# A change to a kernel

A Trainium2 kernel in raw Bass. Each change is traced through the code before it is run; then its result is given, and at the end why.

## The kernel

This version passes the check below. Parts that the changes do not touch are left out, as marked.

~~~python
from contextlib import ExitStack
import concourse.bass as bass
from concourse import mybir
ALU = mybir.AluOpType
ACT = mybir.ActivationFunctionType
AX = mybir.AxisListType.X
F32 = mybir.dt.float32
BF16 = mybir.dt.bfloat16
I32 = mybir.dt.int32
P = 128
NODES = 125
BIG = float(2.0 ** 100)
# ... lines 13 to 15 left out
KT = 4
GE = KT * P
def ds(start, n):
    return bass.ds(start, n)
def loop(eng, lo, hi, step=1):
    return eng.bass.Fori(lo, hi, step, engines=(eng.engine,), hint_back_edge=True)
def wait(eng, sem, value):
# ... lines 23 to 33 stand in the diff
    def __call__(self, ins):
        self.n += 1
        ins.then_inc(self.sem, 1)
        self.eng.wait_ge(self.sem, self.base + self.n)
    def mark(self, ins):
        self.n += 1
        ins.then_inc(self.sem, 1)
    def sync(self):
        self.eng.wait_ge(self.sem, self.base + self.n)
    def loop(self, hi, step, per, body):
        assert hi % step == 0
        before = self.base + self.n
        with loop(self.eng, 0, hi - step + 1, step) as i0:
            self.base, self.n = i0 * per + before, 0
            body(i0, step)
            self.eng.sem_inc(self.tick, 1)
            assert self.n == per * step, (self.n, per)
        self.base, self.n = before + hi * per, 0
BLOCK_BACK = 4
def blocks_from(eng, table, i0, n, top):
    _, v = eng.bass.values_load_multi_w_load_instructions(
        table[0:1, ds(i0 + BLOCK_LEAD - BLOCK_BACK, n + BLOCK_BACK)], engines=(eng.engine,), min_val=0, max_val=top,
# ... lines 56 to 69 stand in the diff
            link.base, link.n = (i0 - UNROLL) * PER_GROUP + before, 0
        steps(i0, UNROLL, lambda u: (True,) * 4)
# ... lines 72 to 79 stand in the diff
    R = relT.shape[1]
    NB = N // NODES
    assert NB * NODES == N and NODES <= P and NB % 10 == 0 and NB <= 64
    PS = 125
    ES = E // PS
    CUTS = [0, ES * 2 // 25, ES * 6 // 25, ES * 11 // 25, ES * 18 // 25, ES]
    HIDDEN = ES * 23 // 25
# ... lines 87 to 89 left out
    T1 = NG * KT
    MIN_ROUNDS = -(-(-(-E // GE)) // UNROLL)
    NGD = -(-(-(-E // GE)) // 8) * 8
# ... lines 93 to 100 stand in the diff
    PC = KC // 4
    RING = 4
    K_HIST = 2 * (RC // 3)
    HISTS = (TD - 8) // (2 * RC - K_HIST) // 8 * 8
    AB = 2 * NB + 2
    with ExitStack() as ctx:
        def sb(name, shape, dt=F32):
            return ctx.enter_context(nc.sbuf_tensor(name, shape, dt))
        def sem(name):
# ... lines 110 to 116 stand in the diff
        ident_f = sb("ident_f", [P, P])
        ident_b = sb("ident_b", [P, P], BF16)
        x0 = sb("x0", [P, NB, C])
        p12 = sb("p12", [P, 2 * R])
# ... lines 121 to 124 left out
        rel_dst = sb("rel_dst", [P, NGD, KT])
# ... lines 126 to 128 left out
        const_rdy = sem("const_rdy")
        rec_e = sb("rec_e", [P, T1, 4], I32)
# ... lines 131 to 134 left out
        tick = sem("tick")
        staged = [sem(f"staged{h}") for h in range(2)]
        scattered = [sem(f"scattered{h}") for h in range(2)]
        def stage_scatter(sp, b, h):
            wait(sp, scattered[h], b * 256)
            t0 = b * 32 + h * 16
            sp.dma_start(stage_row[:, h, :], row[:, ds(t0, 16)]).then_inc(staged[h], 16)
# ... lines 142 to 148 stand in the diff
                    in_=stage_rec[:, h, j, :], in_offset=None).then_inc(scattered[h], 16)
        with ExitStack() as ph:
            def sb1(name, shape, dt=F32):
                return ph.enter_context(nc.sbuf_tensor(name, shape, dt))
            def ps1(name, shape, dt=F32):
                return ph.enter_context(nc.psum_tensor(name, shape, dt))
            def sem1(name):
                return ph.enter_context(nc.semaphore(name))
# ... lines 157 to 212 left out
            hot_rdy, hot_used = sem1("hot_rdy"), sem1("hot_used")
# ... lines 214 to 354 left out
            def _(dve):
                link = Chain(dve, dv, dtick1)
                def block_of(to, nodes):
                    link(dve.tensor_scalar(to, nodes, 2.0 ** 14 / NODES, 64.0, ALU.mult, ALU.add))
                    link(dve.tensor_scalar(to, to, 14, None, ALU.logical_shift_right))
# ... lines 360 to 468 left out
                dve.sem_inc(lim_rdy, 1)
# ... lines 470 to 473 left out
                def hots(t, j):
                    wait(dve, hot_used, t - 7)
                    dve.tensor_scalar(lo_hot[:, j, :], iota_b[:, 0:P], lo_t[:, ds(t, 1)], None, ALU.is_equal)
                    dve.tensor_scalar(hi_hot[:, j, :], iota_b[:, 0:64], hi_t[:, ds(t, 1)], None, ALU.is_equal
                                      ).then_inc(hot_rdy, 1)
# ... lines 479 to 491 left out
                link(dve.scalar_tensor_tensor(out=rel_dst[:], in0=win_f[:].unsqueeze(2).broadcast_to([P, NGD, KT]),
                                              scalar=-float(NODES), in1=dst_t[:], op0=ALU.mult, op1=ALU.add))
                dve.wait_ge(hot_used, TD)
# ... lines 495 to 500 stand in the diff
        acc = sb("acc", [P, NB, C + 1])
        m_run = sb("m_run", [P, NB])
        inv = sb("inv", [P, NB])
        a_split = sb("a_split", [P, NB, 3, R], BF16)
        cuts4 = [(b, min(b + 4, NB)) for b in range(0, NB, 4)]
        half_cut = cuts4[len(cuts4) // 2][0]
        class Project:
            def __init__(self, ph, tag, src, rhs, k, cols, ready):
                self.src, self.rhs, self.k, self.cols, self.ready = src, rhs, k, cols, ready
                self.turned = ph.enter_context(nc.sbuf_tensor(f"turned_{tag}", [P, 2, 4, P], F32))
                self.ps_e = ph.enter_context(nc.psum_tensor(f"ps_e_{tag}", [P, 2, 4, P], F32))
                self.ps_a = ph.enter_context(nc.psum_tensor(f"ps_a_{tag}", [P, 2, 4, P], F32))
                self.turned_rdy, self.copied, self.made, self.taken = (
                    ph.enter_context(nc.semaphore(f"{n}_{tag}")) for n in ("turned_rdy", "copied", "made", "taken"))
            def tensor(self, pe):
                def product(i, lo, hi):
                    pe.wait_ge(self.copied, i + 1)
                    wait(pe, self.taken, i - 1)
                    for b in range(lo, hi):
                        mm = pe.matmul(self.ps_a[:, i % 2, b - lo, 0:self.cols], lhsT=self.turned[0:self.k, i % 2, b - lo, :],
                                       rhs=self.rhs[0:self.k, 0:self.cols], start=True, stop=True)
                    mm.then_inc(self.made, 1)
                for i, (lo, hi) in enumerate(cuts4):
                    pe.wait_ge(self.ready, 1 if hi <= half_cut else 2)
                    wait(pe, self.copied, i - 1)
                    for b in range(lo, hi):
                        mm = pe.transpose(self.ps_e[0:self.k, i % 2, b - lo, :], self.src[:, b, 0:self.k], ident_f[:])
                    mm.then_inc(self.turned_rdy, 1)
                    if i:
                        product(i - 1, *cuts4[i - 1])
                product(len(cuts4) - 1, *cuts4[-1])
            def scalar(self, act, take=None, then={}):
                for i, (lo, hi) in enumerate(cuts4):
                    if i in then:
                        then[i]()
                    act.wait_ge(self.turned_rdy, i + 1)
                    wait(act, self.made, i - 1)
                    act.activation(self.turned[0:self.k, i % 2, 0:hi - lo, :], self.ps_e[0:self.k, i % 2, 0:hi - lo, :],
                                   ACT.Copy).then_inc(self.copied, 1)
                    if take and i:
                        self.take(act, take, i - 1)
                if take:
                    self.take(act, take, len(cuts4) - 1)
            def take(self, eng, take, i):
                lo, hi = cuts4[i]
                eng.wait_ge(self.made, i + 1)
                take(lo, hi, self.ps_a[:, i % 2, 0:hi - lo, 0:self.cols]).then_inc(self.taken, 1)
        class Tables:
# ... lines 549 to 555 stand in the diff
            def scalar(self, act, then={}):
                self.project.scalar(act, lambda lo, hi, ps: act.activation(self.a_all[:, lo:hi, :], ps, ACT.Copy), then)
# ... lines 558 to 569 stand in the diff
                    sp.dma_start(tab_d[self.hop][lo * NODES:hi * NODES].rearrange("(b p) w -> p b w", p=NODES),
                                 tab[0:NODES, lo:hi, :]
                                 ).then_inc(self.tab_st, 16)
                sp.wait_ge(self.tab_st, 32)
        with ExitStack() as ph:
            def sb2(name, shape, dt=F32):
                return ph.enter_context(nc.sbuf_tensor(name, shape, dt))
            def sem2(name):
                return ph.enter_context(nc.semaphore(name))
# ... lines 579 to 587 left out
            ps_p = ph.enter_context(nc.psum_tensor("ps_p", [P, 3, 128], F32))
            rows_rdy = sem2("rows_rdy")
# ... lines 590 to 606 left out
            def _(pe):
# ... lines 608 to 610 left out
                pe.matmul(ps_p[C:C + 1, 2, 0:R], lhsT=fcb[:], rhs=rel[:], start=True, stop=True).then_inc(p_rdy, 1)
# ... lines 612 to 676 left out
        halves = ((0, half_cut), (half_cut, NB))
# ... lines 678 to 694 left out
        for hop in range(2):
            with ExitStack() as ph:
                def sbh(name, shape, dt=F32):
                    return ph.enter_context(nc.sbuf_tensor(f"{name}_{hop}", shape, dt))
                def psh(name, shape, dt=F32):
                    return ph.enter_context(nc.psum_tensor(f"{name}_{hop}", shape, dt))
                def semh(name):
                    return ph.enter_context(nc.semaphore(f"{name}_{hop}"))
                if hop:
                    with ExitStack() as st:
                        rows_rdy, dvt = semh("rows_rdy"), semh("dvt")
                        tables = Tables(st, hop, rows_rdy)
                        with nc.Block() as block:
# ... lines 708 to 715 left out
                            def _(dve):
                                link = Chain(dve, dvt)
                                for n, (lo, hi) in enumerate(halves):
                                    finish(dve, link, n + 1, lo, hi)
                                    dve.sem_inc(rows_rdy, 1)
# ... lines 721 to 724 left out
                            def _(sp):
                                tables.sync(sp)
                stage_idx = sbh("stage_idx", [P, 2, 16], I32)
# ... lines 728 to 756 stand in the diff
                    return eng.value_load(n_extra[0:1, 0:1], min_val=0, max_val=NG // UNROLL - MIN_ROUNDS) + MIN_ROUNDS
                with nc.Block() as block:
                    @block.sync
                    def _(sp):
                        def half(it, h):
# ... lines 762 to 782 stand in the diff
                                        out=rows[:, h * 4 + g, k, :], out_offset=None, in_=tab_d[hop],
                                        in_offset=bass.IndirectOffsetOnAxis(ap=stage_idx[:, h, j:j + 1], axis=0)
                                    ).then_inc(landed[h * 4 + g], 16)
                        pool_n = live(pool)
                        for h in range(2):
                            half(0, h)
                        with loop(pool, 1, pool_n) as it:
                            for h in range(2):
# ... lines 791 to 809 stand in the diff
                            wait(pe, lower_rdy, g)
                            for k in range(KT):
                                mm = pe.transpose(ps_hot[:, k * P:(k + 1) * P], hot[:, p, k, :], ident_b[:])
                            mm.then_inc(hot_turned, 1)
                        def scores(g, p, u, bb):
                            wait(pe, landed[u], (g - u) * 8 + 64)
                            wait(pe, hot_t_rdy, g + 1)
                            wait(pe, score_rdy, g - 1)
                            for k in range(KT):
                                for j in range(3):
# ... lines 820 to 827 stand in the diff
                            wait(pe, added, g - 1)
                            for k in range(KT):
                                mm = pe.matmul(ps_g[:, p, 0:C + 1], lhsT=prob[:, p, k * P:(k + 1) * P],
                                               rhs=rows[:, u, k, 0:C + 1], start=(k == 0), stop=(k == KT - 1))
                            mm.then_inc(summed, 1)
                        def body(i, u, stages, block_of):
# ... lines 834 to 847 stand in the diff
                        def body(i, u, stages, _):
                            _, a, b, c = stages
                            p = (u - 1) % 2
                            if a:
                                g = i - 1
# ... lines 853 to 873 stand in the diff
                        link = Chain(dve, dvh)
# ... lines 875 to 888 stand in the diff
                                                            lo_e[:, ds(i * KT + k, 1)], None, ALU.is_equal)
                                    if last:
                                        ins.then_inc(hot_rdy, 1)
                            if z:
                                wait(dve, hot_turned, i - 1)
                            one_hot(0)
# ... lines 895 to 913 stand in the diff
                                for k in range(KT):
                                    ins = dve.scalar_tensor_tensor(
                                        out=picked[:, k, :], in0=iota_f[:, 0:R], scalar=typ_e[:, ds(g * KT + k, 1)],
# ... lines 917 to 935 stand in the diff
                        dve.wait_ge(added, n)
                        dve.sem_inc(dtick, 1)
        with ExitStack() as ph:
            def sbl(name, shape, dt=F32):
                return ph.enter_context(nc.sbuf_tensor(name, shape, dt))
            def psl(name, shape, dt=F32):
                return ph.enter_context(nc.psum_tensor(name, shape, dt))
# ... lines 943 to 956 stand in the diff
                    return v[:, lo:hi].unsqueeze(2).broadcast_to([P, hi - lo, C])
                link(dve.tensor_reduce(mean[:, lo:hi], x0[:, lo:hi], AX, ALU.add))
                link(dve.tensor_scalar(mean[:, lo:hi], mean[:, lo:hi], 1.0 / C, None, ALU.mult))
# ... lines 960 to 962 left out
                dve.tensor_scalar(var[:, lo:hi], var[:, lo:hi], 1.0 / C, 1e-5, ALU.mult, ALU.add).then_inc(var_rdy, 1)
                dve.wait_ge(sd_rdy, n)
                link(dve.reciprocal(var[:, lo:hi], var[:, lo:hi]))
                link(dve.tensor_tensor(x0[:, lo:hi], cen[:, lo:hi], wide(var), ALU.mult))
            def root(act, n, lo=0, hi=NB):
# ... lines 968 to 974 stand in the diff
                    def _(dve):
                        link = Chain(dve, dvy)
                        left = iter(range(len(cuts4)))
                        def take_next():
                            i = next(left, None)
                            if i is not None:
                                times_w.take(dve, lambda lo, hi, ps: dve.tensor_tensor(
                                    y[:, lo:hi, :], ps, dis[:, lo:hi].unsqueeze(2).broadcast_to([P, hi - lo, C]), ALU.mult), i)
# ... lines 983 to 989 left out
                        for n, (lo, hi) in enumerate(halves):
                            finish(dve, weave(2) if n else link, 3 + n, lo, hi)
                            step = weave(len(cuts4) // 2 - 3) if n else link
# ... lines 993 to 1000 stand in the diff
                        norm_root(act, 3, *halves[0])
                        root(act, 1, *halves[0])
# ... lines 1003 to 1005 left out
                    def _(pe):
                        times_w.tensor(pe)
# ... lines 1008 to 1016 stand in the diff
                "near_rdy", "summed_y", "added_y", "tick_y", "dvl", "fin_rdy", "out_st"))
            staged = [seml(f"staged_y{h}") for h in range(2)]
            landed = [seml(f"landed_y{i}") for i in range(4)]
            dtick_l = seml("dtick_l")
            AHEAD = 5
            with nc.Block() as block:
                @block.sync
                def _(sp):
                    sweeps = sp.value_load(n_sweeps[0:1, 0:1], min_val=1, max_val=NB // 2 + 1)
                    with loop(sp, 0, sweeps) as w:
                        with loop(sp, 0, NGD // 8) as it:
                            for h in range(2):
                                sp.wait_ge(summed, w * NGD + it * 8 + (h * 4 - 4 + AHEAD))
                                sp.dma_start(stage_idx[:, h, :], src_cols[:, ds(it * 8 + h * 4, 4), :]
                                             .rearrange("p g k -> p (g k)")).then_inc(staged[h], 16)
                    for n, (lo, hi) in enumerate(halves):
                        sp.wait_ge(fin_rdy, n + 1)
                        sp.dma_start(out[lo * NODES:hi * NODES].rearrange("(b p) c -> p b c", p=NODES),
                                     x0[0:NODES, lo:hi, :]).then_inc(out_st, 16)
                    sp.wait_ge(out_st, 32)
                @block.gpsimd
                def _(pool):
                    sweeps = pool.value_load(n_sweeps[0:1, 0:1], min_val=1, max_val=NB // 2 + 1)
                    with loop(pool, 0, sweeps) as w:
# ... lines 1041 to 1055 stand in the diff
                def _(pe):
                    pe.sem_inc(summed, AHEAD)
                    sweeps = pe.value_load(n_sweeps[0:1, 0:1], min_val=1, max_val=NB // 2 + 1)
                    with loop(pe, 0, sweeps) as w:
                        with loop(pe, 0, NGD - 3, 4) as i0:
                            for u in range(4):
                                f = w * NGD + i0 + u
                                pe.wait_ge(landed[u], (w * NGD + i0) * 16 + 64)
                                pe.wait_ge(near_rdy, f + 1)
# ... lines 1065 to 1073 stand in the diff
                    link = Chain(dve, dvl)
                    dve.sem_inc(added, AHEAD)
                    sweeps = dve.value_load(n_sweeps[0:1, 0:1], min_val=1, max_val=NB // 2 + 1)
# ... lines 1077 to 1083 stand in the diff
                        first = dve.value_load(window0[0:1, ds(i, 1)], min_val=0, max_val=NB - 1)
                        t = total[0:NODES, ds(first + w * 2, 2), :]
                        dve.wait_ge(summed, f + 1 + AHEAD)
                        dve.wait_ge(added, f + AHEAD)
                        dve.tensor_tensor(t, t, ps_g[0:NODES, u % 2, 0:2 * C].rearrange("p (j c) -> p j c", j=2), ALU.add).then_inc(added, 1)
                    with loop(dve, 0, sweeps) as w:
                        f0 = w * NGD
# ... lines 1091 to 1099 left out
                        dve.tensor_scalar(rel_dst[:], rel_dst[:], -2.0 * NODES, None, ALU.add).then_inc(dvl, 1)
                        dve.wait_ge(dvl, w + 1)
                        dve.sem_inc(dtick_l, 1)
                    link.base = sweeps
                    for n, (lo, hi) in enumerate(halves):
# ... lines 1105 to 1110 left out
                        dve.sem_inc(fin_rdy, 1)
# ... lines 1112 to 1138 left out
~~~

## The check

Each version is built for the chip and then run in the instruction-level simulator with its race detector on. The run must end, and the outputs must be finite and agree with the reference within bounds. A version can fail by a data race, a semaphore race, a deadlock, NaN or inf, wrong values, a read of memory that it has not written, or a refusal by the build. The simulator fills memory that was never written with NaN and refuses most reads of bytes that still belong to an earlier tile.

## Change 1, to the kernel above

~~~diff
--- before.py
+++ after.py
@@ -23,11 +23,11 @@
     if isinstance(value, int) and value <= 0:
         return
     eng.wait_ge(sem, value)
-def wait_pool(pool, tick, sem, value):
+def wait_tick(eng, tick, sem, value):
     if isinstance(value, int) and value <= 0:
         return
-    pool.wait_ge(sem, value)
-    pool.sem_inc(tick, 1)
+    eng.wait_ge(sem, value)
+    eng.sem_inc(tick, 1)
 class Chain:
     def __init__(self, eng, sem, tick=None):
         self.eng, self.sem, self.tick, self.base, self.n = eng, sem, tick, 0, 0
@@ -56,14 +56,15 @@
         skip_runtime_bounds_check_because="the table is held below the number of blocks")
     return v
 BLOCK_LEAD = 8
-LAG = 3
+LAGS = (0, 1, 3, 4)
+LAG = LAGS[-1]
 UNROLL = 8
 def pipelined(eng, n, body, table=None, top=0, link=None):
     def steps(i0, count, flags):
         v = blocks_from(eng, table, i0, UNROLL if count == UNROLL else 0, top) if table is not None else None
         for u in range(count):
             body(i0 + u, u, flags(u), (lambda d, u=u: v[BLOCK_BACK + u - d]))
-    steps(0, UNROLL, lambda u: (True, u >= 1, u >= 2, u >= 3))
+    steps(0, UNROLL, lambda u: tuple(u >= lag for lag in LAGS))
     before = link.base + link.n if link else 0
     with loop(eng, UNROLL, n - UNROLL + 1, UNROLL) as i0:
         if link:
@@ -72,8 +73,8 @@
         assert not link or link.n == PER_GROUP * UNROLL, link.n
     if link:
         link.base, link.n = (n - UNROLL) * PER_GROUP + before, 0
-    steps(n, LAG, lambda u: (False, u < 1, u < 2, True))
-PER_GROUP = 8
+    steps(n, LAG, lambda u: tuple(u < lag for lag in LAGS))
+PER_GROUP = 7
 def gnn_kernel(nc, x, src, dst, typ, relT, fc_w, fc_b, w_ih, w_hh, h_col, h_mat, b_ih, b_hh, out):
     N, C = x.shape
     E = src.shape[0]
@@ -93,8 +94,10 @@
     GP = NGD // 4
     GLAST = E // GE
     TD = NGD * KT
-    W = 128
     ONE, SC = C, C + 1
+    W = SC + 3 * R // 2
+    SB = 2 * SC
+    assert 3 * R % 2 == 0
     FLAT = C * C
     KC = FLAT // P
     RC = 3 * FLAT // 512
@@ -110,7 +113,8 @@
             return ctx.enter_context(nc.semaphore(name))
         rec_d = nc.dram_tensor("rec_d", (P * T1, 4), I32).ap()
         tab_d = [nc.dram_tensor(f"tab{h}_d", (N, W), F32).ap() for h in range(2)]
-        y_d = nc.dram_tensor("y_d", (N, C), F32).ap()
+        y_d = nc.dram_tensor("y_d", (N, 3 * C), BF16).ap()
+        s_d = [nc.dram_tensor(f"s{h}_d", (4, GE), F32).ap() for h in range(2)]
         gate_d = nc.dram_tensor("gate_d", (2 * RC, 512), F32).ap()
         iota_f = sb("iota_f", [P, 512])
         iota_b = sb("iota_b", [P, 256], BF16)
@@ -142,7 +146,7 @@
             sp.dma_start(stage_rec[:, h].rearrange("p t f -> p (t f)"),
                          rec[:, ds(t0, 16), :].rearrange("p t f -> p (t f)")).then_inc(staged[h], 16)
         def scatter(pool, b, h):
-            wait_pool(pool, tick, staged[h], b * 32 + 32)
+            wait_tick(pool, tick, staged[h], b * 32 + 32)
             for j in range(16):
                 pool.indirect_dma_start(
                     out=rec_d, out_offset=bass.IndirectOffsetOnAxis(ap=stage_row[:, h, j:j + 1], axis=0),
@@ -495,6 +499,7 @@
                 link(dve.tensor_scalar(deg[:], ps_deg[:, 0:NB], 1.0, None, ALU.add))
                 link(dve.tensor_copy(dis[:], deg[:]))
         tab = sb("tab", [P, NB, W])
+        tab_b = tab[:].rearrange("p b w -> p (b w)").bitcast(BF16).rearrange("p (b w) -> p b w", b=NB)
         lo_e = sb("lo_e", [P, T1])
         typ_e = sb("typ_e", [P, T1])
         dst_e = sb("dst_e", [P, T1], I32)
@@ -549,7 +554,7 @@
             def __init__(self, ph, hop, rows_rdy):
                 self.hop = hop
                 self.a_all = ph.enter_context(nc.sbuf_tensor(f"a_all_{hop}", [P, NB, 2 * R], F32))
-                self.project = Project(ph, hop, tab, p12, P, 2 * R, rows_rdy)
+                self.project = Project(ph, hop, tab, p12, C + 1, 2 * R, rows_rdy)
                 self.tab_rdy, self.tab_st = (ph.enter_context(nc.semaphore(f"{n}_{hop}")) for n in ("tab_rdy", "tab_st"))
             def tensor(self, pe):
                 self.project.tensor(pe)
@@ -558,12 +563,15 @@
             def vector(self, dve, link):
                 for half, (lo, hi) in enumerate(((0, half_cut), (half_cut, NB))):
                     dve.wait_ge(self.project.taken, len(cuts4) // 2 if half == 0 else len(cuts4))
-                    a = self.a_all[:, lo:hi, 0:R]
-                    dve.tensor_copy(tab[:, lo:hi, SC:SC + R], self.a_all[:, lo:hi, R:2 * R]).then_inc(self.tab_rdy, 1)
-                    for j in range(3):
-                        link(dve.tensor_copy(a_split[:, lo:hi, j, :], a))
-                        if j < 2:
-                            link(dve.tensor_tensor(a, a, a_split[:, lo:hi, j, :], ALU.subtract))
+                    tails = [tab_b[:, lo:hi, SB + j * R:SB + (j + 1) * R] for j in range(3)]
+                    heads = [a_split[:, lo:hi, j, :] for j in range(3)]
+                    for a, parts in ((self.a_all[:, lo:hi, R:2 * R], tails), (self.a_all[:, lo:hi, 0:R], heads)):
+                        for j in range(2):
+                            link(dve.tensor_copy(parts[j], a))
+                            link(dve.tensor_tensor(a, a, parts[j], ALU.subtract))
+                        link(dve.tensor_copy(parts[2], a))
+                        if parts is tails:
+                            dve.sem_inc(self.tab_rdy, 1)
             def sync(self, sp):
                 for half, (lo, hi) in enumerate(((0, half_cut), (half_cut, NB))):
                     sp.wait_ge(self.tab_rdy, half + 1)
@@ -728,29 +736,30 @@
                 rows = sbh("rows", [P, 8, KT, W])
                 hot = sbh("hot", [P, 2, KT, P], BF16)
                 hot_t = sbh("hot_t", [P, 2, GE], BF16)
-                lower = sbh("lower", [P, 2, GE], BF16)
+                lower = sbh("lower", [P, 4, GE], BF16)
+                s_wide = sbh("s_wide", [P, 4, GE])
+                rows_b = rows[:].rearrange("p u k w -> p (u k w)").bitcast(BF16).rearrange(
+                    "p (u k w) -> p u k w", u=8, k=KT)
                 picked = sbh("picked", [P, KT, R])
                 s_raw = sbh("s_raw", [P, 2, KT])
-                score = sbh("score", [P, 2, KT])
+                score = sbh("score", [P, 4, KT])
                 masked = sbh("masked", [P, 2, GE])
-                m_group = sbh("m_group", [P, 2])
                 m_new = sbh("m_new", [P, 2])
+                m_old = sbh("m_old", [P, 2])
                 m_neg = sbh("m_neg", [P, 2])
-                m_diff = sbh("m_diff", [P, 2, 2])
-                alpha = sbh("alpha", [P, 2, 2])
+                m_diff = sbh("m_diff", [P, 2])
+                alpha = sbh("alpha", [P, 2])
                 prob_t = sbh("prob_t", [P, 2, GE])
                 prob = sbh("prob", [P, 2, GE])
-                kept = sbh("kept", [P, 2, C + 1])
                 ps_hot = psh("ps_hot", [P, 2 * GE], BF16)
                 ps_x = psh("ps_x", [P, 2, 512])
-                ps_s = psh("ps_s", [P, 2, GE])
                 ps_p = psh("ps_p", [P, GE])
                 ps_g = psh("ps_g", [P, 2, 512])
-                (hot_rdy, hot_turned, hot_t_rdy, lower_rdy, x_rdy, score_rdy, s_spread, masked_rdy, exp_rdy, p_turned,
+                (hot_rdy, hot_turned, hot_t_rdy, lower_rdy, x_rdy, score_rdy, s_out, s_in, masked_rdy, exp_rdy, p_turned,
                  prob_rdy, summed, added, tick, dvh) = map(semh, (
-                     "hot_rdy", "hot_turned", "hot_t_rdy", "lower_rdy", "x_rdy", "score_rdy", "s_spread", "masked_rdy",
+                     "hot_rdy", "hot_turned", "hot_t_rdy", "lower_rdy", "x_rdy", "score_rdy", "s_out", "s_in", "masked_rdy",
                      "exp_rdy", "p_turned", "prob_rdy", "summed", "added", "tick", "dvh"))
-                dtick = semh("dtick")
+                dtick, sp_tick = semh("dtick"), semh("sp_tick")
                 landed = [semh(f"landed{i}") for i in range(8)]
                 staged = [semh(f"staged{h}") for h in range(2)]
                 def live(eng):
@@ -762,21 +771,34 @@
                             for g in range(4):
                                 wait(sp, landed[h * 4 + g], it * 64)
                             sp.dma_start(stage_idx[:, h, :], dst_e[:, ds((it * 8 + h * 4) * KT, 16)]).then_inc(staged[h], 16)
+                        def spread(g, u):
+                            slot = u % 4
+                            wait_tick(sp, sp_tick, score_rdy, g + 1)
+                            wait(sp, masked_rdy, g - 3)
+                            sp.dma_start(s_d[hop][slot].rearrange("(p k) -> p k", k=KT), score[:, slot, :]).then_inc(s_out, 16)
+                            wait(sp, s_out, g * 16 + 16)
+                            sp.dma_start(s_wide[:, slot, :], s_d[hop][slot:slot + 1].broadcast_to([P, GE])).then_inc(s_in, 16)
+                        def round_of(it, after=True):
+                            for u in range(8):
+                                spread(it * 8 + u, u)
+                                if after and u % 4 == 3:
+                                    half(it + 1, u // 4)
                         rounds = live(sp)
                         for h in range(2):
                             half(0, h)
-                        with loop(sp, 1, rounds) as it:
-                            for h in range(2):
-                                half(it, h)
+                        round_of(0)
+                        with loop(sp, 1, rounds - 1) as it:
+                            round_of(it)
+                        round_of(rounds - 1, after=False)
                     @block.gpsimd
                     def _(pool):
                         def half(it, h):
                             g0 = it * 8 + h * 4
-                            wait_pool(pool, tick, summed, g0 - 7)
-                            wait_pool(pool, tick, staged[h], it * 16 + 16)
+                            wait_tick(pool, tick, summed, g0 - 7)
+                            wait_tick(pool, tick, staged[h], it * 16 + 16)
                             for g in range(4):
                                 if g:
-                                    wait_pool(pool, tick, summed, g0 + g - 7)
+                                    wait_tick(pool, tick, summed, g0 + g - 7)
                                 for k in range(KT):
                                     j = g * KT + k
                                     pool.indirect_dma_start(
@@ -791,19 +813,12 @@
                                 half(it, h)
                     @block.tensor
                     def _(pe):
-                        def spread(g, p):
-                            wait(pe, score_rdy, g + 1)
-                            wait(pe, masked_rdy, g - 1)
-                            for k in range(KT):
-                                mm = pe.transpose(ps_s[:, p, k * P:(k + 1) * P],
-                                                  score[:, p, k:k + 1].broadcast_to([P, P]), ident_f[:])
-                            mm.then_inc(s_spread, 1)
                         def turn_prob(g, p):
                             wait(pe, exp_rdy, g + 1)
                             wait(pe, prob_rdy, g)
                             for k in range(KT):
-                                mm = pe.transpose(ps_p[:, k * P:(k + 1) * P], prob_t[:, p, k * P:(k + 1) * P],
-                                                  ident_f[:])
+                                mm = pe.transpose(ps_p[:, k * P:(k + 1) * P],
+                                                  prob_t[:, p, :].rearrange("h (e k) -> h e k", k=KT)[:, :, k], ident_f[:])
                             mm.then_inc(p_turned, 1)
                         def turn_hot(g, p):
                             wait(pe, hot_rdy, g + 1)
@@ -820,8 +835,10 @@
                                     pe.matmul(ps_x[:, p, k * R:(k + 1) * R], lhsT=hot_t[:, p, k * P:(k + 1) * P],
                                               rhs=a_split[:, ds(bb, 1), j, :].rearrange("p a r -> p (a r)"),
                                               start=(k == 0 and j == 0), stop=False, skip_group_check=True)
-                            mm = pe.matmul(ps_x[:, p, 0:KT * R], lhsT=ident_f[:], rhs=rows[:, u, :, SC:SC + R],
-                                           start=False, stop=True, skip_group_check=True)
+                            for j in range(3):
+                                mm = pe.matmul(ps_x[:, p, 0:KT * R], lhsT=ident_b[:],
+                                               rhs=rows_b[:, u, :, SB + j * R:SB + (j + 1) * R],
+                                               start=False, stop=(j == 2), skip_group_check=True)
                             mm.then_inc(x_rdy, 1)
                         def sums(g, p, u):
                             wait(pe, prob_rdy, g + 1)
@@ -834,14 +851,12 @@
                             _, a, b, c = stages
                             if a:
                                 turn_hot(i - 1, (u - 1) % 2)
-                            if b:
-                                spread(i - 2, u % 2)
                             if c:
-                                turn_prob(i - 3, (u - 3) % 2)
+                                turn_prob(i - 4, u % 2)
                             if a:
                                 scores(i - 1, (u - 1) % 2, (u - 1) % 8, block_of(1))
                             if c:
-                                sums(i - 3, (u - 3) % 2, (u - 3) % 8)
+                                sums(i - 4, u % 2, (u - 4) % 8)
                         pipelined(pe, live(pe) * UNROLL, body, group_block, NB - 1)
                     @block.scalar
                     def _(act):
@@ -853,21 +868,22 @@
                                 wait(act, hot_turned, g + 1)
                                 wait(act, x_rdy, g - 1)
                                 act.activation(hot_t[:, p, :], ps_hot[:, 0:GE], ACT.Copy).then_inc(hot_t_rdy, 1)
-                                wait(act, masked_rdy, g - 1)
-                                act.activation(lower[:, p, :], ps_hot[:, 0:GE], ACT.Copy, bias=-BIG, scale=BIG
-                                               ).then_inc(lower_rdy, 1)
+                                wait(act, masked_rdy, g - 3)
+                                act.activation(lower[:, (u - 1) % 4, :].rearrange("h (e k) -> h k e", k=KT),
+                                               ps_hot[:, 0:GE].rearrange("h (k e) -> h k e", k=KT), ACT.Copy,
+                                               bias=-BIG, scale=BIG).then_inc(lower_rdy, 1)
                             if c:
-                                g = i - 3
+                                g, q = i - 4, u % 2
                                 wait(act, p_turned, g + 1)
                                 wait(act, summed, g - 1)
-                                act.activation(prob[:, p, :], ps_p[:], ACT.Copy).then_inc(prob_rdy, 1)
+                                act.activation(prob[:, q, :], ps_p[:], ACT.Copy).then_inc(prob_rdy, 1)
                             if b:
-                                g, q = i - 2, 1 - p
+                                g, q = i - 3, (u - 3) % 2
                                 wait(act, masked_rdy, g + 1)
                                 wait(act, p_turned, g - 1)
                                 act.activation(prob_t[:, q, :], masked[:, q, :], ACT.Exp, bias=m_neg[:, q:q + 1])
                                 wait(act, added, g - 1)
-                                act.activation(alpha[:, q, :], m_diff[:, q, :], ACT.Exp).then_inc(exp_rdy, 1)
+                                act.activation(alpha[:, q:q + 1], m_diff[:, q:q + 1], ACT.Exp).then_inc(exp_rdy, 1)
                         pipelined(act, live(act) * UNROLL, body)
                     @block.vector
                     def _(dve):
@@ -875,14 +891,17 @@
                         def body(i, u, stages, block_of):
                             z, a, b, c = stages
                             if b:
-                                g, p = i - 2, u % 2
-                                bb = block_of(2)
+                                g, p = i - 3, (u - 3) % 2
+                                m_of = m_run[:, ds(block_of(3), 1)]
                                 wait(dve, lower_rdy, g + 1)
                                 wait(dve, exp_rdy, g - 1)
-                                wait(dve, s_spread, g + 1)
+                                wait(dve, s_in, g * 16 + 16)
+                                link.sync()
+                                link(dve.tensor_scalar(m_old[:, p:p + 1], m_of, 1.0, None, ALU.mult))
                                 dve.sem_inc(dtick, 1)
-                                link.mark(dve.tensor_tensor_reduce(masked[:, p, :], lower[:, p, :], ps_s[:, p, :], 1.0,
-                                                                   -3e38, ALU.add, ALU.max, m_group[:, p:p + 1]))
+                                link.mark(dve.tensor_tensor_reduce(masked[:, p, :], lower[:, (u - 3) % 4, :],
+                                                                   s_wide[:, (u - 3) % 4, :], 1.0, m_old[:, p:p + 1],
+                                                                   ALU.add, ALU.max, m_new[:, p:p + 1]))
                             def one_hot(k, last=False):
                                 if z:
                                     ins = dve.tensor_scalar(hot[:, u % 2, k, :], iota_b[:, 0:P],
@@ -895,19 +914,14 @@
                             one_hot(1)
                             if b:
                                 link.sync()
-                                link.mark(dve.tensor_tensor(m_new[:, p:p + 1], m_run[:, ds(bb, 1)], m_group[:, p:p + 1],
-                                                            ALU.max))
+                                dve.tensor_tensor(m_diff[:, p:p + 1], m_old[:, p:p + 1], m_new[:, p:p + 1], ALU.subtract)
+                                dve.tensor_scalar(m_neg[:, p:p + 1], m_new[:, p:p + 1], -1.0, None, ALU.mult
+                                                  ).then_inc(masked_rdy, 1)
                             one_hot(2)
-                            if b:
-                                link.sync()
-                                dve.tensor_tensor(m_diff[:, p, 0:1], m_run[:, ds(bb, 1)], m_new[:, p:p + 1], ALU.subtract)
-                                dve.tensor_tensor(m_diff[:, p, 1:2], m_group[:, p:p + 1], m_new[:, p:p + 1], ALU.subtract)
-                                dve.tensor_scalar(m_neg[:, p:p + 1], m_group[:, p:p + 1], -1.0, None, ALU.mult
-                                                  ).then_inc(masked_rdy, 1)
                             one_hot(3, last=True)
                             if b:
                                 wait(dve, masked_rdy, g + 1)
-                                link.mark(dve.tensor_scalar(m_run[:, ds(bb, 1)], m_new[:, p:p + 1], 1.0, None, ALU.mult))
+                                link.mark(dve.tensor_scalar(m_of, m_new[:, p:p + 1], 1.0, None, ALU.mult))
                             if a:
                                 g, q = i - 1, (u - 1) % 2
                                 wait(dve, x_rdy, g + 1)
@@ -917,19 +931,18 @@
                                         in1=ps_x[:, q, k * R:(k + 1) * R], op0=ALU.is_equal, op1=ALU.mult,
                                         accum_out=s_raw[:, q, k:k + 1])
                                     link.mark(ins)
-                                wait(dve, s_spread, g - 1)
+                                wait(dve, s_out, g * 16 - 48)
                                 link.sync()
-                                dve.scalar_tensor_tensor(out=score[:, q, :], in0=s_raw[:, q, :], scalar=0.2,
+                                dve.scalar_tensor_tensor(out=score[:, (u - 1) % 4, :], in0=s_raw[:, q, :], scalar=0.2,
                                                          in1=s_raw[:, q, :], op0=ALU.mult, op1=ALU.max
                                                          ).then_inc(score_rdy, 1)
                             if c:
-                                g, q = i - 3, (u - 3) % 2
-                                sums_of = acc[:, ds(block_of(3), 1), :].rearrange("p a c -> p (a c)")
+                                g, q = i - 4, u % 2
+                                sums_of = acc[:, ds(block_of(4), 1), :].rearrange("p a c -> p (a c)")
                                 wait(dve, summed, g + 1)
                                 wait(dve, added, g)
-                                link(dve.tensor_scalar(kept[:, q, :], sums_of, alpha[:, q, 0:1], None, ALU.mult))
-                                dve.scalar_tensor_tensor(out=sums_of, in0=ps_g[:, q, 0:C + 1], scalar=alpha[:, q, 1:2],
-                                                         in1=kept[:, q, :], op0=ALU.mult, op1=ALU.add
+                                dve.scalar_tensor_tensor(out=sums_of, in0=sums_of, scalar=alpha[:, q:q + 1],
+                                                         in1=ps_g[:, q, 0:C + 1], op0=ALU.mult, op1=ALU.add
                                                          ).then_inc(added, 1)
                         n = live(dve) * UNROLL
                         pipelined(dve, n, body, group_block, NB - 1, link)
@@ -943,14 +956,18 @@
             def seml(name):
                 return ph.enter_context(nc.semaphore(name))
             y = sbl("y", [P, NB, C])
+            y_parts = rec_e[:].rearrange("p t f -> p (t f)").bitcast(BF16)[:, 0:NB * 3 * C].rearrange(
+                "p (b j c) -> p b j c", b=NB, j=3)
             total = sbl("total", [P, AB, C])
+            y_rest = total[:, 0:NB, :]
             cen = acc[:, :, 0:C]
             ssq = tab[:, :, 0:C]
             mean = sbl("mean", [P, NB])
             var = sbl("var", [P, NB])
-            rows = sbl("y_rows", [P, 4, KT, C])
+            rows = sbl("y_rows", [P, 4, KT, 3, C], BF16)
             stage_idx = sbl("stage_src", [P, 2, 16], I32)
-            near = sbl("near", [P, 2, KT, 2 * NODES])
+            near = a_split[:].rearrange("p b j r -> p (b j r)")[:, 0:2 * KT * 2 * NODES].rearrange(
+                "p (u k n) -> p u k n", u=2, k=KT)
             var_rdy, sd_rdy = seml("var_rdy"), seml("sd_rdy")
             def layernorm(dve, link, n, lo=0, hi=NB):
                 def wide(v):
@@ -968,7 +985,7 @@
                 act.wait_ge(var_rdy, n)
                 act.activation(var[:, lo:hi], var[:, lo:hi], ACT.Sqrt).then_inc(sd_rdy, 1)
             with ExitStack() as st:
-                x_rdy, y_rdy, y_st, dvy = map(seml, ("x_rdy", "y_rdy", "y_st", "dvy"))
+                x_rdy, parts_rdy, y_st, dvy = map(seml, ("x_rdy", "parts_rdy", "y_st", "dvy"))
                 times_w = Project(st, "y", x0, weight, C, C, x_rdy)
                 with nc.Block() as block:
                     @block.vector
@@ -993,8 +1010,17 @@
                             step(dve.tensor_tensor(x0[:, lo:hi], x0[:, lo:hi], tab[:, lo:hi, 0:C], ALU.add))
                             layernorm(dve, step, n + 1, lo, hi)
                             dve.sem_inc(x_rdy, 1)
-                        for i in cuts4:
-                            take_next()
+                        for n, (lo, hi) in enumerate(halves):
+                            for i in cuts4 if n else cuts4[:len(cuts4) // 2]:
+                                take_next()
+                            dve.wait_ge(times_w.taken, len(cuts4) // 2 if n == 0 else len(cuts4))
+                            v = y[:, lo:hi]
+                            for j in range(2):
+                                link(dve.tensor_copy(y_parts[:, lo:hi, j, :], v))
+                                link(dve.tensor_tensor(y_rest[:, lo:hi], v, y_parts[:, lo:hi, j, :], ALU.subtract))
+                                v = y_rest[:, lo:hi]
+                            dve.tensor_copy(y_parts[:, lo:hi, 2, :], v).then_inc(parts_rdy, 1)
+                        dve.wait_ge(parts_rdy, 2)
                         dve.memset(total[:], 0.0)
                     @block.scalar
                     def _(act):
@@ -1008,9 +1034,9 @@
                     @block.sync
                     def _(sp):
                         for half, (lo, hi) in enumerate(halves):
-                            sp.wait_ge(times_w.taken, len(cuts4) // 2 if half == 0 else len(cuts4))
-                            sp.dma_start(y_d[lo * NODES:hi * NODES].rearrange("(b p) w -> p b w", p=NODES), y[0:NODES, lo:hi, :]
-                                         ).then_inc(y_st, 16)
+                            sp.wait_ge(parts_rdy, half + 1)
+                            sp.dma_start(y_d[lo * NODES:hi * NODES].rearrange("(b p) w -> p b w", p=NODES),
+                                         y_parts[0:NODES, lo:hi].rearrange("p b j c -> p b (j c)")).then_inc(y_st, 16)
                         sp.wait_ge(y_st, 32)
             ps_g = psl("ps_gy", [P, 2, 512])
             near_rdy, summed, added, tick, dvl, fin_rdy, out_st = map(seml, (
@@ -1041,15 +1067,15 @@
                         with loop(pool, 0, NGD // 8) as it:
                             for h in range(2):
                                 f0 = w * NGD + it * 8 + h * 4
-                                wait_pool(pool, tick, summed, f0 - 3 + AHEAD)
-                                wait_pool(pool, tick, staged[h], (w * (NGD // 8) + it) * 16 + 16)
+                                wait_tick(pool, tick, summed, f0 - 3 + AHEAD)
+                                wait_tick(pool, tick, staged[h], (w * (NGD // 8) + it) * 16 + 16)
                                 for g in range(4):
                                     if g:
-                                        wait_pool(pool, tick, summed, f0 + g - 3 + AHEAD)
+                                        wait_tick(pool, tick, summed, f0 + g - 3 + AHEAD)
                                     for k in range(KT):
                                         j = g * KT + k
                                         pool.indirect_dma_start(
-                                            out=rows[:, g, k, :], out_offset=None, in_=y_d,
+                                            out=rows[:, g, k].rearrange("p j c -> p (j c)"), out_offset=None, in_=y_d,
                                             in_offset=bass.IndirectOffsetOnAxis(ap=stage_idx[:, h, j:j + 1], axis=0)
                                         ).then_inc(landed[g], 16)
                 @block.tensor
@@ -1065,9 +1091,11 @@
                                 pe.wait_ge(added, f - 1 + AHEAD)
                                 for j in range(2):
                                     for k in range(KT):
-                                        mm = pe.matmul(ps_g[0:NODES, u % 2, j * C:(j + 1) * C],
-                                                       lhsT=near[:, u % 2, k, j * NODES:(j + 1) * NODES],
-                                                       rhs=rows[:, u, k, :], start=(k == 0), stop=(k == KT - 1))
+                                        for s in range(3):
+                                            mm = pe.matmul(ps_g[0:NODES, u % 2, j * C:(j + 1) * C],
+                                                           lhsT=near[:, u % 2, k, j * NODES:(j + 1) * NODES],
+                                                           rhs=rows[:, u, k, s, :], start=(k == 0 and s == 0),
+                                                           stop=(k == KT - 1 and s == 2))
                                 mm.then_inc(summed, 1)
                 @block.vector
                 def _(dve):
@@ -1077,7 +1105,7 @@
                     def windows(i, f, u):
                         dve.wait_ge(summed, f - 1 + AHEAD)
                         for k in range(KT):
-                            ins = dve.tensor_scalar(near[:, u % 2, k, :], iota_f[:, 0:2 * NODES], rel_dst[:, ds(i, 1), k],
+                            ins = dve.tensor_scalar(near[:, u % 2, k, :], iota_b[:, 0:2 * NODES], rel_dst[:, ds(i, 1), k],
                                                     None, ALU.is_equal)
                         ins.then_inc(near_rdy, 1)
                     def add(i, f, w, u):
~~~

### Trace

1. Hunks in the diff's order.
   - `wait_pool` becomes `wait_tick`.
   - `LAGS = (0, 1, 3, 4)`; the drain has 4 steps; `PER_GROUP` goes from 8 to 7.
   - `W = SC + 3 * R // 2`; `y_d` becomes three bf16 parts; DRAM `s_d` is new.
   - `tab_b`, `tails` and `rows_b` are bf16 views. Project uses `C + 1` rows.
   - Hop phase: `lower`, `score` and `s_wide` get 4 slots; `m_old` is new; `kept`, `m_group` and `ps_s` go; `s_spread` becomes `s_out` and `s_in`.
   - SP gets `spread` and `round_of`; PE loses `spread`; ACT and DVE lags shift.
   - Last phase: `y_parts` lies in `rec_e`, `y_rest` in `total`, `near` in `a_split`; `rows` is bf16; the sums gain loop `s`.

2. Pipeline count. In the prologue, stage b (lag 3) runs at u=3..7, which is 5 groups. The loop gives n-8 and the drain `u < 3` gives 3, so n in total. Stage c gives 4 + (n-8) + 4 = n. In the drain, `v[BLOCK_BACK + u - d]` takes c at u=0, d=4 to index 0 and u=3 to 3; b at u=2, d=3 gives 3. The slice has 4 entries, so all indices fit.

3. Chain count. Per full trip: `m_old` 1, the reduce mark 1, the `m_of` mark 1, four `picked` marks. That is 7, and `assert not link or link.n == PER_GROUP * UNROLL` is met at 56. The prologue leaves 5·3 + 7·4 = 43 as `before`. Closed.

4. Edge order. `score[p, k]` goes to DRAM by `"(p k) -> p k"`, so position p·4+k. `lower` is written through `"h (e k) -> h k e"`, the same order. `turn_prob` reads `"h (e k) -> h e k"` at `[:, :, k]`, returning edges by k-block. The layouts agree.

5. Softmax arithmetic. The reduce starts from `m_old`, so `m_new` is the running maximum. `m_neg` is -m_new and `m_diff` is m_old - m_new. Both `prob` and `alpha` use that reference, so `sums_of * alpha + ps_g` is the right recurrence. The two-column alpha is no longer needed. The initial `m_run` is in omitted lines.

6. Slot reuse. Is `alpha` overwritten early? ACT waits `added >= g-1`, so group g-2 was added. `masked` and `m_neg` are rewritten after `exp_rdy >= g-1`. `lower` has four slots and ACT waits `masked_rdy >= g-3`, so group g-4 was consumed. `score` waits `s_out >= g*16-48`, which is stores 0..g-4 complete. `s_wide` and the `s_d` slot wait `masked_rdy >= g-3`. All the distances match the slot counts.

7. Does a cycle of waits arise? At trip i, DVE stage b needs `s_in` for i-3, whose score was made in trip i-2. ACT copies hot i-1 before its waits on c and b. PE turns prob i-4, whose exp was made in ACT trip i-1, before scores i-1. DVE c needs summed i-4 after ACT's prob copy. SP stages round 1's first half after `spread(3)`, long before group 8 is needed, and its landed waits concern gathers already issued. With three or more rounds, `round_of(0)`, the loop and the last call cover every group once. `MIN_ROUNDS` depends on E, which is not printed. No cycle appears.

8. `s_out`. SP issues a store, then `wait(sp, s_out, g * 16 + 16)` before going on. Only one store is ever in flight, so its count is unambiguous, and DVE's wait on it is too.

9. `s_in`. The load is `sp.dma_start(s_wide[:, slot, :], ...).then_inc(s_in, 16)`, and SP does not wait for it. Can loads g and g+1 be in flight together while DVE waits `s_in >= g*16+16`? Take g=4 and g=5.
   - DVE waits for 80 at trip 7 before masking group 4.
   - Score 4 is made in DVE trip 5 and score 5 in trip 6. Trip 6 waited only for group 3, `s_in >= 64`.
   - SP issues load 4 once store 4 lands. Then `spread(5)` needs `score_rdy >= 6`, `masked_rdy >= 2` and `s_out >= 96`. None of these needs load 4 to have finished.
   - So loads 4 and 5 can both be incrementing `s_in` while DVE waits for 80.

10. Does the queue order close step 9? Both loads come from SP and spread over 128 partitions, so up to 16 engines post one increment each. The Trainium skill's DMA page states that completion is not FIFO per issuing engine, and that two DMAs in flight sharing one semaphore can let the earlier wait pass early. Engine-wise order keeps an engine's own increments in line, but not those of other engines. For example, 64 + 15 from load 4 + 1 from load 5 gives 80 with one share of slot 0 still missing. Store 5 completing between them says nothing about load 4's engines either. The masked wait orders load g only behind group g-4.

11. The consequence is a wait that different increments can meet, and DVE may read `s_wide[:, 0, :]` while load 4 still writes it. The other multi-load counters differ: `landed` has one semaphore per slot and waits for all four gathers, and `staged` has one per half. The next-but-one load is ordered: score 6 follows DVE's wait for group 4. Only the neighbour g+1 is loose, which is enough.

12. Table hunks. `tails` occupy bf16 columns 2·SC to 2·SC+3R, exactly 2·W. Each tail link waits before `dve.sem_inc(self.tab_rdy, 1)`, so the store reads finished bytes. Project's contraction over C+1 rows matches the row `ps_p[C:C + 1, ...]` folded into the table; the p12 writes are left out. The three `ident_b` products add the bf16 parts in fp32 PSUM, with `stop=(j == 2)`.

13. Last phase. `y_rest` is split from `y` behind `taken` and each step is linked. `dve.wait_ge(parts_rdy, 2)` precedes the memset of `total`. The final part's increment gates the store of each half. `take_next` tolerates exhaustion by `next(left, None)`. `near` compares against `iota_b[:, 0:250]` of 256; integers to 249 are exact in bf16. Its fit in `a_split` needs NB·3·R at least 2000, and the fit of `y_parts` in `rec_e` depends on E; the shapes are not printed.

14. Weighing. Steps 2 to 8 and 12 close on printed lines. Step 9 leaves an unordered pair of 16-count increments on `s_in` from the first groups on. It needs no special data, only SP's issue of load g+1 before load g finishes. The forecast is a semaphore race on `s_in`, met at a DVE wait for it, with the matching read of `s_wide` as its companion. The remaining doubt is whether the detector treats same-queue loads as ordered.

Verdict before the run: it fails with a semaphore race (chance of passing: 27 in 100).

### Result

The version passed the check. It also gave the right result on a Trainium2 chip.

## Why change 1 passed

A near version failed with a data race:

~~~text
RaceCondition: Single-core race (core 0)
READ(m_run) without proper synchronization with prior op WRITE(m_run) which is DVE instruction #11128, but this READ is only synchronized with DVE instructions through #11127.
Prior Instruction I-7502 : DVE TensorScalarPtr wait:S[masked_rdy_0]>=R[DVE_tmp_7432] out=[dt.float32@m_run_set:R[DVE_tmp_7489][[50, 128], [1, 1]]] in=[dt.float32@m_new_0_set:[[2, 128], [1, 1]], 1] op0=AluOpType.mult reverse0=False op1=AluOpType.bypass reverse1=False apply_transpose=False is_tensor_scalar_addr=False is_scalar_tensor_tensor=False is_tensor_tensor_scan=False negate_second_output=False  update:S[dvh_0]++1
[cut]
~~~

From that version to this one:

~~~diff
--- before.py
+++ after.py
@@ -897,4 +897,5 @@
                                 wait(dve, exp_rdy, g - 1)
                                 wait(dve, s_in, g * 16 + 16)
+                                link.sync()
                                 link(dve.tensor_scalar(m_old[:, p:p + 1], m_of, 1.0, None, ALU.mult))
                                 dve.sem_inc(dtick, 1)
~~~

The place easiest to break was the `m_run` recurrence. Group g's `m_of` write is only marked, and the next trip's `m_old` reads `m_run`. In full trips stage a's `link.sync()` follows that mark. In the drain, `u < lag` with `LAGS = (0, 1, 3, 4)` leaves a true only at u=0 but b true at u=0, 1, 2. So u=2 reads after u=1's write, with no a between; stage c no longer has a `link`, and its `added` wait comes after the read.

The near version lacks the `link.sync()` before `m_old`. Its message names that write (`update:S[dvh_0]++1`) and a READ(m_run) synchronised one instruction short. The drain trip is likely: the write's `m_new_0_set` operand (its `_0` is the hop) prints no offset, so its slot appears to be 0, matching `(1 - 3) % 2`. The added line waits for it. On chip the near version was not run; stage c's operation stands between the two.

`s_in` is safe too. `wait(sp, s_out, g * 16 + 16)` precedes load g. Store and load each span 128 partitions, so k = 16. The Trainium skill's DMA page says rings are consumed in order and a semaphore write lands after every earlier write of its engine. Store g+1's full count therefore implies load g landed, increments included, before load g+1 is issued.

The trace in hindsight. The forecast was wrong. Step 10 went wrong: "Store 5 completing between them says nothing about load 4's engines either." It took the page's lack of FIFO completion, which bites when the later DMA uses fewer engines than the earlier, and skipped the strongly ordered semaphore write on the same page. Load 4 precedes store 5 on SP's queue, both use all 16 engines, and SP waits `s_out >= 96` before load 5. The 64 + 15 + 1 count in step 10 therefore cannot occur.

Step 9's claim that both loads can be incrementing falls with it, as do step 11's "Only the neighbour g+1 is loose" and step 14's ranking.

No step visited the `m_run` write and read across drain trips. Step 2 listed which stages run there and step 3 counted the marks, but neither asked which wait covers the last mark once stage a is off. `steps(n, LAG, lambda u: tuple(u < lag for lag in LAGS))` and the new `link.sync()` showed it.

To carry over. When pipeline lags change, check in each drain trip which wait covers a value carried to the next trip once a later stage's sync is off. Before calling two same-queue HWDGE loads racing on one semaphore, check whether a full-count wait on a 16-engine DMA queued between them already orders them.
